# A change to a kernel

A Trainium2 kernel in raw Bass. Each change is traced through the code before it is run; then its result is given, and at the end why.

## The inputs

The reference program's inputs, by name, type and shape:

~~~text
x: float32 [4, 256, 128]
ctx_1024: float32 [4, 1601, 128]
mask_Bx1xSxS2_if1: int32 [4, 1, 256, 1601]
L0_xattn_Wqkv: float32 [384, 128]
L0_xattn_Wout: float32 [128, 128]
L0_xattn_b_out: float32 [128]
L0_xattn_Wgate: float32 [128, 128]
L0_xattn_b_gate: float32 [128]
L0_xattn_gamma: float32 [128]
L0_xattn_beta: float32 [128]
L0_ffn_weight: float32 [128, 128]
L0_ffn_aux_weight1: float32 [128, 128]
L0_ffn_aux_weight2: float32 [128, 128]
L0_ffn_bias: float32 [128]
L1_xattn_wq: float32 [128, 128]
L1_xattn_bq: float32 [128]
L1_xattn_wk: float32 [128, 128]
L1_xattn_bk: float32 [128]
L1_xattn_wv: float32 [128, 128]
L1_xattn_bv: float32 [128]
L1_xattn_wo: float32 [128, 128]
L1_xattn_bo: float32 [128]
L1_ffn_gate_W: float32 [128, 8]
L1_ffn_gate_b: float32 [8]
L1_ffn_expert_W: float32 [8, 128, 128]
L1_ffn_expert_b: float32 [8, 128]
~~~

## The kernel

This version passes the check below. Parts that the changes do not touch are left out, as marked.

~~~python
from contextlib import ExitStack, contextmanager
import concourse.bass as bass
from concourse import mybir
import numpy as np
NB, SQ, SK, D = 4, 256, 1601, 128
H, HD = 16, 8
E = 8
NT = NB * SQ
KT = (SK + 127) // 128
LAST = SK - 128 * (KT - 1)
SKP = 128 * KT
HG = 4
NG = H // HG
BASIS, WIN = 128, 13
TERMS = [(0, 0), (0, 1), (1, 0), (1, 1), (0, 2), (2, 0)]
BIAS_ROWS = WIN * len(TERMS)
SHIFT_ROW = BIAS_ROWS
HEAD_ROW = BIAS_ROWS + 2
ROWS = HEAD_ROW + HD * len(TERMS)
VC = HD + 1
# ... lines 21 to 27 left out
AX = mybir.AxisListType
# ... lines 29 to 31 left out
COLS = [(c, min(512, SK - c)) for c in range(0, SK, 512)]
@contextmanager
def stage(nc, G):
    used = []
    def sem(name):
        used.append(nc.alloc_semaphore(name=name))
        return used[-1]
    G["sem"] = sem
# ... lines 40 to 225 stand in the diff
        sq = ctx.enter_context(nc.sbuf_tensor(f"ln_sq_{tag}", [128, NT], F32))
        sems = [G["sem"](f"{n}_{tag}") for n in
                ("ln_mean", "ln_centred", "ln_squared", "ln_var", "ln_dev", "ln_rstd", "ln_normed", "ln_done")]
        mean, centred, squared, var, dev, rstd, normed, done = sems
        block = ctx.enter_context(nc.Block())
# ... lines 231 to 233 left out
        def _(pe):
            for n in range(2):
                last = pe.matmul(ps[:, n, :], ones_mean[:], src[:, 512 * n:512 * n + 512], start=True, stop=True)
            last.then_inc(mean, 1)
            pe.wait_ge(squared, 1)
            for n in range(2):
                last = pe.matmul(ps[:, 2 + n, :], ones_mean[:], sq[:, 512 * n:512 * n + 512], start=True, stop=True)
            last.then_inc(var, 1)
        @block.scalar
        def _(act):
            act.wait_ge(var, 1)
            act.activation(sq[:], var_ps, ACT.Sqrt, bias=G["eps"][:, 0:1]).then_inc(dev, 1)
# ... lines 246 to 258 left out
def prepare_queries(nc, G, layer, xn):
    ps = G["ps"]
    with ExitStack() as ctx:
        def sb(name, shape, dt=F32):
            return ctx.enter_context(nc.sbuf_tensor(f"{name}{layer}", shape, dt))
        def sem(name):
            return G["sem"](f"{name}{layer}")
# ... lines 266 to 269 left out
        w_in, q_ready, qc, qs, q_full, hi, rest, mid, lo, stored = (sem(n) for n in
            ("qw_in", "q_ready", "q_cos", "q_sin", "q_fulls", "q_hi", "q_rest", "q_mid", "q_lo", "q_stored"))
        if layer == 0:
            wqs = sb("wqs", [128, 128])
            rc = sb("q_cos_t", [128, SQ])
            rs = sb("q_sin_t", [128, SQ])
            loads = [(wq, G["L0_wq"]), (wqs, G["L0_wq_swap"]), (rc, G["q_cos"]), (rs, G["q_sin"])]
        else:
            bq = sb("bq", [128, 1])
            loads = [(wq, G["L1_wq"]), (bq, G["L1_bq"])]
        block = ctx.enter_context(nc.Block())
        @block.sync
        def _(sp):
            for dst, src in loads:
                sp.dma_start(dst[:], src).then_inc(w_in, 16)
# ... lines 285 to 290 stand in the diff
            for n in range(2):
                last = pe.matmul(ps[:, n, :], wq[:], xn[:, 512 * n:512 * n + 512], start=True, stop=True)
                if layer == 0:
                    last = pe.matmul(ps[:, 2 + n, :], wqs[:], xn[:, 512 * n:512 * n + 512], start=True, stop=True)
            last.then_inc(q_ready, 1)
        @block.vector
        def _(dve):
            dve.wait_ge(w_in, 16 * len(loads))
# ... lines 299 to 320 left out
def attention(nc, G, layer, att):
    ps, kst, qst, checks = G["ps"], G["k_side"], G["q_side"], G["checks"]
    bias = layer == 0
    QS = 2 if bias else 1
    with ExitStack() as ctx:
        def sb(name, shape, dt=F32):
            return ctx.enter_context(nc.sbuf_tensor(f"{name}{layer}", shape, dt))
        def sem(name):
            return G["sem"](f"{name}_{layer}")
# ... lines 330 to 338 left out
        (k_in, q_in, v_in, v_tile, sampled, sample_used, max_turned, shift_ready,
         shift_in, scores_ready, probs_ready, probs_used, acc_ready, acc_copied, picked, den_ready,
         den_below, den_inside, all_inside, batch_done, init, v_slot_free, slot_free) = (sem(n) for n in (
            "k_in", "q_in", "v_in", "v_tile", "sampled", "sample_used", "max_turned", "shift_ready",
            "shift_in", "scores_ready", "probs_ready", "probs_used", "acc_ready", "acc_copied", "picked", "den_ready",
            "den_below", "den_inside", "all_inside", "batch_done", "init", "v_slot_free", "slot_free"))
        if bias:
            gq = sb("bias_q", [BIAS_ROWS, KT, SQ], BF16)
# ... lines 347 to 353 stand in the diff
        @block.sync
        def _(sp):
            def load_k(b, slot):
                kd = G["k_dram"][layer, b].rearrange("(h d) s k -> d s h k", d=HD)
                for n, (_, kpart) in enumerate(TERMS):
                    r = HEAD_ROW + HD * n
                    sp.dma_start(kst[r:r + HD, slot, :, 0:SK], kd[:, kpart, :, :]).then_inc(k_in, 16)
            def load_q(b, slot):
                src = G["q_dram"][layer].rearrange("(h d) s (b n) -> d s b h n", d=HD, n=SQ)
# ... lines 363 to 373 left out
            def load_mask(b):
                for c in range(2 if bias else 0):
                    sp.wait_ge(mask_seen, 2 * b + c + 1)
                    sp.dma_start(mask_q[:], G["mask"][b, 128 * c:128 * c + 128]).then_inc(mask_in, 16)
            sp.wait_ge(init, n_init)
            if bias:
                sp.dma_start(gq[:], G["bias_q"]).then_inc(const_in, 16)
            load_q(0, 0)
            load_k(0, 0)
# ... lines 383 to 389 stand in the diff
                load_q(b + 1, (b + 1) % 2)
                sp.wait_ge(k_in, 16 * len(TERMS) * (b + 1))
# ... lines 392 to 397 stand in the diff
        def _(pool):
            pool.memset(vfix[:].rearrange("p s h c -> p (s h c)"), 0.0).then_inc(init, 1)
            pool.memset(zeros[:], 0.0).then_inc(init, 1)
            pool.wait_ge(init, n_init)
# ... lines 402 to 430 left out
        def _(pe):
# ... lines 432 to 539 left out
            clear_sums()
            with pe.Fori(0, NB - 1) as b:
                batch(b, False)
# ... lines 543 to 551 stand in the diff
            if bias:
                dve.sem_inc(mask_seen, 1)
                dve.sem_inc(bias_rows, 1)
# ... lines 555 to 629 left out
    ps, checks = G["ps"], G["checks"]
# ... lines 631 to 633 left out
        least_ready, turned, lowest_ready = (G["sem"](f"{n}{layer}") for n in ("least_ready", "least_turned", "lowest_ready"))
        block = ctx.enter_context(nc.Block())
        @block.tensor
        def _(pe):
            pe.wait_ge(least_ready, 1)
            pe.transpose(ps[0:1, 0, 0:128], least[:], G["ident"][:]).then_inc(turned, 1)
        @block.vector
        def _(dve):
            dve.tensor_reduce(least[:], checks[:, cols[0]:cols[1]], AX.X, ALU.min).then_inc(least_ready, 1)
            dve.wait_ge(turned, 1)
            dve.tensor_reduce(lowest[:], ps[0:1, 0, 0:128], AX.X, ALU.min).then_inc(lowest_ready, 1)
            dve.wait_ge(lowest_ready, 1)
            dve.tensor_scalar(G["redo"][:], lowest[:], 0.5, None, ALU.is_lt)
def attention_full_maximum(nc, G, layer, att):
    ps = G["ps"]
    bias = layer == 0
    QS = 2 if bias else 1
    with ExitStack() as ctx:
        def sb(name, shape, dt=F32):
            return ctx.enter_context(nc.sbuf_tensor(f"{name}_redo{layer}", shape, dt))
        def sem(name):
            return G["sem"](f"{name}_redo_{layer}")
        kst, qst = G["k_side"], G["q_side"]
# ... lines 657 to 664 left out
        num = sb("num", [128, SQ])
# ... lines 666 to 671 left out
        if bias:
            gq = sb("bias_q", [BIAS_ROWS, KT, SQ], BF16)
            bias_rows = sem("bias_rows")
        else:
            mk = sb("mask_keys", [128, KT, SQ], I32)
            mk01 = mk[:].bitcast(F32)
            spare = qst[:, 2:4].rearrange("p s h n -> p (s h n)")
            mq, mqn = (spare.bitcast(t)[:, 0:2 * SK].rearrange("p (c k) -> p c k", k=SK) for t in (I32, F32))
# ... lines 680 to 686 stand in the diff
        n_init = 4
        TB = KT * NG
        block = ctx.enter_context(nc.Block())
        @block.sync
        def _(sp):
            with sp.If(sp.value_load(G["redo"][0:1, 0:1], min_val=0, max_val=1) > 0):
# ... lines 693 to 700 left out
                def batch(b, prefetch):
                    sp.wait_ge(batch_done, b + 1)
                    for n, (qpart, _) in enumerate(TERMS):
                        r = HEAD_ROW + HD * n
                        for s in range(QS):
                            src = G["q_dram"][layer].rearrange("(h d) s (b n) -> d s b h n", d=HD, n=SQ)[:, qpart, b]
# ... lines 707 to 765 left out
        def _(pe):
            with pe.If(pe.value_load(G["redo"][0:1, 0:1], min_val=0, max_val=1) > 0):
# ... lines 768 to 813 left out
                with pe.Fori(0, NB) as b:
# ... lines 815 to 850 left out
                    for k in range(2):
                        for g in range(NG):
# ... lines 853 to 859 stand in the diff
        def _(dve):
            with dve.If(dve.value_load(G["redo"][0:1, 0:1], min_val=0, max_val=1) > 0):
                dve.memset(qst[0:HEAD_ROW, 1].rearrange("p h n -> p (h n)"), 0.0).then_inc(init, 1)
                dve.memset(mx[:].rearrange("p c h -> p (c h)"), 0.0).then_inc(init, 1)
                dve.wait_ge(init, n_init)
                dve.sem_inc(max_done, 2)
                dve.sem_inc(batch_done, 1)
                if bias:
                    dve.wait_ge(const_in, 16)
                with dve.Fori(0, NB) as b:
# ... lines 870 to 915 left out
                    else:
                        def mask(t, g, rows=128):
# ... lines 918 to 921 left out
                            dve.tensor_tensor(pr, pr, m, ALU.mult).then_inc(probs_masked, 1)
                        with dve.Fori(0, KT - 1) as t:
                            for g in range(NG):
# ... lines 925 to 930 stand in the diff
                        dve.reciprocal(rden[:], ps[:, 7, 0:SQ]).then_inc(den_ready, 1)
                        dve.wait_ge(den_ready, b + 1)
                        dve.tensor_tensor(dst, ps[:, 6, 0:SQ], rden[:], ALU.mult).then_inc(batch_done, 1)
                    else:
                        dve.tensor_copy(num[:], ps[:, 6, 0:SQ]).then_inc(num_ready, 1)
# ... lines 936 to 943 stand in the diff
                        dve.reciprocal(rden[:], rden[:]).then_inc(den_ready, 1)
                        dve.wait_ge(den_ready, 2 * b + 2)
                        dve.wait_ge(num_fixed, b + 1)
                        dve.tensor_tensor(dst, num[:], rden[:], ALU.mult).then_inc(batch_done, 1)
def linear(pe, ps, bank, w, x):
    for n in range(2):
        last = pe.matmul(ps[:, bank + n, :], w, x[:, 512 * n:512 * n + 512], start=True, stop=True)
    return last
def gate_output(nc, G, x, xn, att):
    ps = G["ps"]
    with ExitStack() as ctx:
# ... lines 955 to 959 left out
        w_in, o_ps, o_ready, z_ps, e_ready, e1, nb_ready, gate, diff, gated, plus = (
            G["sem"](n) for n in
            ("wo_in", "o_ps", "o_ready", "z_ps", "exp_ready", "exp_plus_one", "nb_ready", "gate_ready", "diff_ready",
             "gated", "residual_added"))
        block = ctx.enter_context(nc.Block())
        @block.sync
        def _(sp):
            sp.dma_start(w[:], G["L0_w_out_gate"]).then_inc(w_in, 16)
            sp.dma_start(bb[:], G["L0_b_out_gate"]).then_inc(w_in, 16)
        @block.tensor
        def _(pe):
            pe.wait_ge(w_in, 32)
            linear(pe, ps, 0, w[:, 0, :], att).then_inc(o_ps, 1)
            pe.wait_ge(o_ready, 1)
            linear(pe, ps, 2, w[:, 1, :], o).then_inc(z_ps, 1)
        @block.scalar
        def _(act):
            act.wait_ge(z_ps, 1)
            act.wait_ge(nb_ready, 1)
            act.activation(g[:], ps[:, 2:4, :].rearrange("p a n -> p (a n)"), ACT.Exp, bias=nb[:, 0:1], scale=-1.0)\
                .then_inc(e_ready, 1)
# ... lines 981 to 1001 left out
def three_linear_tanh(nc, G, x, xn):
    ps = G["ps"]
    with ExitStack() as ctx:
# ... lines 1005 to 1007 left out
        w_in, prod, hidden, tanh_done = (G["sem"](n) for n in ("wf_in", "prod", "hidden", "tanh"))
        block = ctx.enter_context(nc.Block())
        @block.sync
        def _(sp):
# ... lines 1012 to 1017 stand in the diff
            for n in range(3):
                if n:
                    pe.wait_ge(hidden, n)
                linear(pe, ps, 2 * n, w[:, n, :], h[n - 1] if n else xn).then_inc(prod, 1)
        @block.scalar
        def _(act):
            act.wait_ge(w_in, 64)
            act.wait_ge(prod, 3)
            act.activation(h[2][:], ps[:, 4:6, :].rearrange("p a n -> p (a n)"), ACT.Tanh, bias=bb[:, 0:1])\
                .then_inc(tanh_done, 1)
        @block.vector
        def _(dve):
            for n in range(2):
                dve.wait_ge(prod, n + 1)
                dve.tensor_copy(h[n][:], ps[:, 2 * n:2 * n + 2, :].rearrange("p a n -> p (a n)")).then_inc(hidden, 1)
            dve.wait_ge(tanh_done, 1)
            dve.tensor_tensor(x[:], x[:], h[2][:], ALU.add)
def project_output(nc, G, x, att):
    ps = G["ps"]
# ... lines 1037 to 1039 left out
        w_in, v_full, prod, added = (G["sem"](n) for n in ("w1_in", "v_full", "o1_ps", "added"))
        block = ctx.enter_context(nc.Block())
        @block.sync
        def _(sp):
            sp.dma_start(w[:], G["L1_wo"]).then_inc(w_in, 16)
            sp.dma_start(bb[:], G["L1_bvo"]).then_inc(w_in, 16)
        @block.tensor
        def _(pe):
            pe.wait_ge(w_in, 32)
            pe.wait_ge(v_full, 1)
            linear(pe, ps, 0, w[:], att).then_inc(prod, 1)
        @block.vector
        def _(dve):
            dve.wait_ge(w_in, 32)
            dve.tensor_scalar(att[:], att[:], bb[:, 0:1], None, ALU.add).then_inc(v_full, 1)
            dve.wait_ge(prod, 1)
            dve.scalar_tensor_tensor(out=x[:], in0=ps[:, 0:2, :].rearrange("p a n -> p (a n)"), scalar=bb[:, 1:2],
                                     in1=x[:], op0=ALU.add, op1=ALU.add)
def experts(nc, G, x, xn):
    ps = G["ps"]
    TT = NT // 128
    with ExitStack() as ctx:
        def sb(name, shape, dt=F32):
            return ctx.enter_context(nc.sbuf_tensor(name, shape, dt))
        def sem(name):
            return G["sem"](name)
        gw = sb("gate_w", [128, E])
        gb = sb("gate_b", [1, E])
# ... lines 1068 to 1080 left out
        w_in, gs_ps, ct_ps, ct_sb, yp, yd, base_ps, done, out_sem = (sem(n) for n in (
            "we_in", "gate_ps", "comb_turned", "comb_t_ready", "expert_ps", "expert_used", "base_ps", "y_done", "out_done"))
        step = sem("gate_step")
        exp_ready = sem("gate_exp")
        block = ctx.enter_context(nc.Block())
        @block.sync
        def _(sp):
            for dst, src in ((gw, G["gate_w"]), (gb, G["gate_b"]), (ew, G["expert_w"]), (eb, G["expert_b"]),
                             (tri, G["lower_index"])):
                sp.dma_start(dst[:], src).then_inc(w_in, 16)
            sp.wait_ge(done, TT)
            sp.dma_start(G["out"].rearrange("(t p) d -> p t d", p=128), y[:]).then_inc(out_sem, 16)
            sp.wait_ge(out_sem, 16)
# ... lines 1094 to 1116 left out
        def _(act):
            act.wait_ge(step, 3)
            act.activation(pr[:], s[:], ACT.Exp).then_inc(exp_ready, 1)
# ... lines 1120 to 1171 left out
def program(nc, G):
    with ExitStack() as ctx:
        def sb(name, shape, dt=F32):
            return ctx.enter_context(nc.sbuf_tensor(name, shape, dt))
        G["ps"] = ctx.enter_context(nc.psum_tensor("ps", [128, 8, 512], F32))
# ... lines 1177 to 1183 stand in the diff
        G["k_side"] = sb("k_side", [ROWS, 2, H, SKP], BF16)
        G["q_side"] = sb("q_side", [ROWS, 4, H, SQ], BF16)
        G["checks"] = sb("checks", [128, 4 * NB])
        G["redo"] = sb("redo", [1, 1], I32)
        with stage(nc, G):
            loaded = G["sem"]("loaded")
            with nc.Block() as block:
                @block.sync
                def _(sp):
                    for dst, src in ((ident, G["ident_in"]), (pick, G["pick_in"]), (x, G["x_t"]), (gb0, G["L0_gb"])):
                        sp.dma_start(dst[:], src).then_inc(loaded, 16)
                    sp.wait_ge(loaded, 64)
                @block.vector
                def _(dve):
                    dve.memset(G["ones_mean"][:], 1.0 / D)
                    dve.memset(G["ones_row"][:], 1.0)
                    dve.memset(G["eps"][:], 1e-5)
        G["ident"], G["pick"] = ident, pick
# ... lines 1202 to 1210 stand in the diff
            run(prepare_queries, 0, xq)
        run(attention, 0, att)
        run(decide, 0)
# ... lines 1214 to 1225 left out
def shape_constants():
# ... lines 1227 to 1235 left out
        at = (np.arange(n) + 0.5) * BASIS / n - 0.5
# ... lines 1237 to 1244 left out
    bias_k = np.zeros((BIAS_ROWS, SKP), np.uint16)
    gp, rp = parts(gq), parts(rk)
    for t in range(KT):
        k0, k1 = 128 * t, min(128 * t + 128, SK)
# ... lines 1249 to 1259 left out
    scale = HD ** -0.5
# ... lines 1261 to 1273 left out
    }
def lay_out(v):
    swap = np.arange(D).reshape(H, 2, HD // 2)[:, ::-1].reshape(D)
# ... lines 1277 to 1283 stand in the diff
        "L0_gb": np.concatenate([col(v["L0_xattn_gamma"]), col(v["L0_xattn_beta"])], 1),
        "L0_w_out_gate": np.stack([v["L0_xattn_Wout"].T, v["L0_xattn_Wgate"].T], 1),
        "L0_b_out_gate": np.concatenate([col(v["L0_xattn_b_out"]), col(v["L0_xattn_b_gate"])], 1),
# ... lines 1287 to 1294 left out
def kernel(**inputs):
# ... lines 1296 to 1300 left out
    G = {k: nc.dram_tensor(f"in_{k}", a.shape, mybir.dt.from_np(a.dtype), kind="ExternalInput").ap()
         for k, a in arrays.items()}
    for k in ("bias_q", "bias_k", "ones_rows", "zero_row"):
        G[k] = G[k].bitcast(BF16)
    G["out"] = nc.dram_tensor("out", (NT, D), F32, kind="ExternalOutput").ap()
    G["k_dram"] = nc.dram_tensor("k_scratch", (2, NB, 128, 3, SK), BF16).ap()
    G["q_dram"] = nc.dram_tensor("q_scratch", (2, 128, 3, NT), BF16).ap()
    G["v_dram"] = nc.dram_tensor("v_scratch", (2, NB, 128, KT, H, VC), F32).ap()
# ... lines 1309 to 1311 left out
~~~

## The check

Each version is built for the chip and then run in the instruction-level simulator with its race detector on. The run must end, and the outputs must be finite and agree with the reference within bounds. A version can fail by a data race, a semaphore race, a deadlock, NaN or inf, wrong values, a read of memory that it has not written, or a refusal by the build. The simulator fills memory that was never written with NaN and refuses most reads of bytes that still belong to an earlier tile.

## Change 1, to the kernel above

~~~diff
--- before.py
+++ after.py
@@ -40,186 +40,304 @@
     yield
     nc.clear_and_free_semaphores(used)
     nc.all_engine_barrier()
-def set_up_key_side(nc, G):
-    kst = G["k_side"]
-    pads_zero, rows_in = (G["sem"](n) for n in ("pads_zero", "rows_in"))
-    with nc.Block() as block:
-        @block.gpsimd
-        def _(pool):
-            for s in range(2):
-                pool.memset(kst[64:ROWS, s, :, SK:SKP], 0.0).then_inc(pads_zero, 1)
+def prepare_keys(nc, G):
+    ps = G["ps"]
+    CT = [(0, 4), (4, 7), (7, 10), (10, KT)]
+    NC = len(CT)
+    CK = [(128 * t0, min(128 * t1, SK)) for t0, t1 in CT]
+    T_BANK, K1_BANK, V0_BANK, V1_BANK = 0, 1, 2, 3
+    K0_BANK, K0S_BANK = (4, 6), (5, 7)
+    with ExitStack() as ctx:
+        def sb(name, shape, dt=F32):
+            return ctx.enter_context(nc.sbuf_tensor(name, shape, dt))
+        def sem(name):
+            return G["sem"](name)
+        kst, qst = G["k_side"], G["q_side"]
+        tok = sb("ctx_tokens", [128, KT, D])
+        ct = sb("ctx_turned", [128, SK])
+        cn = sb("ctx_normed", [128, 2, 512])
+        stats = sb("row_stats", [128, KT, 6])
+        mv = sb("mean_var", [128, KT, 2])
+        rstd = sb("rstd", [128, KT])
+        k0 = sb("k0", [128, 2, 512])
+        kp0 = sb("k0_parts", [128, 2, 3, 512], BF16)
+        k1 = sb("k1", [128, 2, 512])
+        kp1 = sb("k1_parts", [128, 2, 3, 512], BF16)
+        v0 = sb("v0", [128, 2, 4, H, VC])
+        v1 = sb("v1", [128, 2, 4, H, VC])
+        w = {n: sb(f"w_{n}", [128, 128]) for n in ("L0_wk", "L0_wk_swap", "L0_wv", "L1_wk", "L1_wv")}
+        gb = sb("gb", [128, 2])
+        bk = sb("bk", [128, 1])
+        tables = qst[:, 0:2].rearrange("p s h n -> p (s h n)").bitcast(F32)
+        rc, rs = tables[:, 0:SK], tables[:, SK:2 * SK]
+        loads = [(w[n], G[n]) for n in w] + [(gb, G["L0_gb"]), (bk, G["L1_bk"]), (rc, G["k_cos"]), (rs, G["k_sin"])]
+        tok_in, ct_in = ([sem(f"{a}_in{n}") for n in range(NC)] for a in ("tok", "ct"))
+        k0_stored, k1_stored, v0_stored, v1_stored = ([sem(f"{a}_stored{s}") for s in range(2)]
+                                                      for a in ("k0", "k1", "v0", "v1"))
+        (w_in, init, stats_ready, var_ready, dev_ready, rstd_ready, normed, turned, cn_ready, k1_ready, k1_taken,
+         v1_ready, v1_copied, k0_ready, k0_cos, k0_sin, v0_ready, v0_copied, k0_full, hi0, rest0, mid0, lo0,
+         rest1, mid1, lo1, stats_seen, rstd_seen, rows_in, tail_clear,
+         tokens_free, turned_free, v0_leaves, k0_leaves) = (sem(n) for n in (
+            "w_in", "init", "stats_ready", "var_ready", "dev_ready", "rstd_ready", "normed", "turned", "cn_ready",
+            "k1_ready", "k1_taken", "v1_ready", "v1_copied", "k0_ready", "k0_cos", "k0_sin", "v0_ready", "v0_copied",
+            "k0_full", "hi0", "rest0", "mid0", "lo0", "rest1", "mid1", "lo1", "stats_seen", "rstd_seen", "rows_in", "tail_clear",
+            "tokens_free", "turned_free", "v0_leaves", "k0_leaves"))
+        n_init = 7
+        block = ctx.enter_context(nc.Block())
+        def rows_of(t):
+            return LAST if t == KT - 1 else 128
         @block.sync
         def _(sp):
-            sp.wait_ge(pads_zero, 2)
+            def load_tokens(b, n):
+                t0, t1 = CT[n]
+                full = t1 if t1 < KT else KT - 1
+                sp.dma_start(tok[:, t0:full, :], G["ctx"][b, 128 * t0:128 * full].rearrange("(t p) d -> p t d", p=128))\
+                  .then_inc(tok_in[n], 16)
+                if t1 == KT:
+                    sp.dma_start(tok[0:LAST, KT - 1, :], G["ctx"][b, SK - LAST:SK]).then_inc(tok_in[n], 16)
+            def load_turned(b, n):
+                sp.dma_start(ct[:, CK[n][0]:CK[n][1]], G["ctx_t"][b, :, CK[n][0]:CK[n][1]]).then_inc(ct_in[n], 16)
+            def chunk(b, n, is_last):
+                c, s = NC * b + n, n % 2
+                (t0, t1), (k_0, k_1) = CT[n], CK[n]
+                if not is_last:
+                    sp.wait_ge(turned, c + 1)
+                    sp.sem_inc(tokens_free, 1)
+                    load_tokens(b + 1, n)
+                sp.wait_ge(v1_copied, c + 2)
+                sp.sem_inc(turned_free, 1)
+                sp.dma_start(G["v_dram"][1, b, :, t0:t1], v1[:, s, 0:t1 - t0]).then_inc(v1_stored[s], 16)
+                if not is_last:
+                    load_turned(b + 1, n)
+                sp.wait_ge(v0_copied, c + 2)
+                sp.sem_inc(v0_leaves, 1)
+                sp.dma_start(G["v_dram"][0, b, :, t0:t1], v0[:, s, 0:t1 - t0]).then_inc(v0_stored[s], 16)
+                sp.wait_ge(lo1, c + 3)
+                sp.dma_start(G["k_dram"][1, b, :, :, k_0:k_1], kp1[:, s, :, 0:k_1 - k_0]).then_inc(k1_stored[s], 16)
+                sp.wait_ge(lo0, c + 2)
+                sp.sem_inc(k0_leaves, 1)
+                sp.dma_start(G["k_dram"][0, b, :, :, k_0:k_1], kp0[:, s, :, 0:k_1 - k_0]).then_inc(k0_stored[s], 16)
             for s in range(2):
-                sp.dma_start(kst[0:BIAS_ROWS, s, 0, :], G["bias_k"]).then_inc(rows_in, 16)
-                sp.dma_start(kst[SHIFT_ROW:HEAD_ROW, s, :, :], G["ones_rows"]).then_inc(rows_in, 16)
+                for stored in (k0_stored, k1_stored, v0_stored, v1_stored):
+                    sp.sem_inc(stored[s], 16)
+            sp.wait_ge(tail_clear, 1)
+            load_tokens(0, 0)
+            load_turned(0, 0)
+            for dst, src in loads:
+                sp.dma_start(dst[:, :], src).then_inc(w_in, 16)
+            for n in range(1, NC):
+                load_tokens(0, n)
+                load_turned(0, n)
+            with sp.Fori(0, NB - 1) as b:
+                for n in range(NC):
+                    chunk(b, n, False)
+            for n in range(NC):
+                chunk(NB - 1, n, True)
+            for s in range(2):
+                for stored in (k0_stored, k1_stored, v0_stored, v1_stored):
+                    sp.wait_ge(stored[s], 16 * (NB * NC // 2 + 1))
             sp.wait_ge(rows_in, 64)
-        @block.vector
-        def _(dve):
-            dve.wait_ge(rows_in, 64)
-            for s in range(2):
-                dve.tensor_copy(kst[0:BIAS_ROWS, s, 1:H, :],
-                                kst[0:BIAS_ROWS, s, 0:1, :].broadcast_to((BIAS_ROWS, H - 1, SKP)))
-def prepare_keys(nc, G, layer):
-    ps, ones_mean = G["ps"], G["ones_mean"]
-    norm = layer == 0
-    with ExitStack() as ctx:
-        def sb(name, shape, dt=F32):
-            return ctx.enter_context(nc.sbuf_tensor(f"{name}{layer}", shape, dt))
-        def sem(name):
-            return G["sem"](f"{name}{layer}")
-        c = sb("ctx_t", [128, SK])
-        a = sb("work_a", [128, SK])
-        b_ = sb("work_b", [128, SK])
-        kp = sb("k_parts", [128, 3, SK], BF16)
-        v = sb("v_out", [128, KT, H, VC])
-        wk = sb("wk", [128, 128])
-        wv = sb("wv", [128, 128])
-        csum = sb("csum", [128, 1])
-        w_in, c_in, mean_ready, centred, squared, var_ready = (sem(n) for n in
-            ("w_in", "c_in", "mean_ready", "centred", "squared", "var_ready"))
-        dev_ready, rstd_ready, normed, c_ready, k_ready, kc_ready, ks_ready = (sem(n) for n in
-            ("dev_ready", "rstd_ready", "normed", "c_ready", "k_ready", "kc_ready", "ks_ready"))
-        k_full, hi_ready, rest1, mid_ready, lo_ready, v_ready, v_copied, k_stored, v_stored, v_ones, csum_ready, vsum_ready, vsum_copied = (
-            sem(n) for n in ("k_full", "hi_ready", "rest1", "mid_ready", "lo_ready", "v_ready", "v_copied",
-                             "k_stored", "v_stored", "v_ones", "csum_ready", "vsum_ready", "vsum_copied"))
-        if norm:
-            wks = sb("wks", [128, 128])
-            gb = sb("gb", [128, 2])
-            rc = sb("rope_c", [128, SK])
-            rs = sb("rope_s", [128, SK])
-            loads = [(wk, G["L0_wk"]), (wks, G["L0_wk_swap"]), (wv, G["L0_wv"]), (gb, G["L0_gb"]),
-                     (rc, G["k_cos"]), (rs, G["k_sin"])]
-        else:
-            bk = sb("bk", [128, 1])
-            loads = [(wk, G["L1_wk"]), (wv, G["L1_wv"]), (bk, G["L1_bk"])]
-        cn = a if norm else c
-        block = ctx.enter_context(nc.Block())
-        @block.sync
-        def _(sp):
-            sp.sem_inc(k_stored, 16)
-            sp.sem_inc(v_stored, 16)
-            for dst, src in loads:
-                sp.dma_start(dst[:], src).then_inc(w_in, 16)
-            with sp.Fori(0, NB) as i:
-                sp.wait_ge(v_ready, i + 1)
-                if not norm:
-                    sp.wait_ge(csum_ready, i + 1)
-                sp.dma_start(c[:], G["ctx_t"][i]).then_inc(c_in, 16)
-                sp.wait_ge(lo_ready, i + 1)
-                sp.dma_start(G["k_dram"][layer, i], kp[:]).then_inc(k_stored, 16)
-                sp.wait_ge(v_copied, i * 4 + 8)
-                sp.dma_start(G["v_dram"][layer, i], v[:]).then_inc(v_stored, 16)
-            sp.wait_ge(k_stored, 16 * (NB + 1))
-            sp.wait_ge(v_stored, 16 * (NB + 1))
         @block.tensor
         def _(pe):
-            pe.sem_inc(v_ready, 1)
-            pe.sem_inc(vsum_ready, 1)
+            for free in (v0_ready,):
+                pe.sem_inc(free, 1)
             pe.wait_ge(w_in, 16 * len(loads))
-            with pe.Fori(0, NB) as i:
-                if norm:
-                    pe.wait_ge(c_in, 16 * i + 16)
-                    pe.wait_ge(kc_ready, i + 1)
-                    pe.wait_ge(v_copied, 4 * i + 4)
-                    for n, (c0, w) in enumerate(COLS):
-                        last = pe.matmul(ps[:, n, 0:w], ones_mean[:], c[:, c0:c0 + w], start=True, stop=True)
-                    last.then_inc(mean_ready, 1)
-                    pe.wait_ge(squared, i + 1)
-                    pe.wait_ge(ks_ready, i + 1)
-                    for n, (c0, w) in enumerate(COLS):
-                        last = pe.matmul(ps[:, 4 + n, 0:w], ones_mean[:], b_[:, c0:c0 + w], start=True, stop=True)
-                    last.then_inc(var_ready, 1)
-                    pe.wait_ge(c_ready, i + 1)
-                    for n, (c0, w) in enumerate(COLS):
-                        pe.matmul(ps[:, n, 0:w], wk[:], cn[:, c0:c0 + w], start=True, stop=True)
-                    for n, (c0, w) in enumerate(COLS):
-                        last = pe.matmul(ps[:, 4 + n, 0:w], wks[:], cn[:, c0:c0 + w], start=True, stop=True)
-                    last.then_inc(k_ready, 1)
-                else:
-                    pe.wait_ge(c_in, 16 * i + 16)
-                    pe.wait_ge(v_copied, 4 * i + 4)
-                    for n, (c0, w) in enumerate(COLS):
-                        last = pe.matmul(ps[:, n, 0:w], wk[:], cn[:, c0:c0 + w], start=True, stop=True)
-                    last.then_inc(k_ready, 1)
-                    pe.wait_ge(csum_ready, i + 2)
-                    pe.wait_ge(vsum_copied, i + 1)
-                    pe.matmul(ps[:, 4, 0:1], wv[:], csum[:], start=True, stop=True).then_inc(vsum_ready, 1)
-                pe.wait_ge(kc_ready, i + 2)
-                for t in range(KT):
-                    w = min(128, SK - 128 * t)
-                    last = pe.matmul(ps[0:w, t // 4, t % 4 * 128:t % 4 * 128 + 128], cn[:, t * 128:t * 128 + w],
-                                     wv[:], start=True, stop=True)
-                last.then_inc(v_ready, 1)
+            def turn(b, n):
+                c = NC * b + n
+                n = n % NC
+                t0, t1 = CT[n]
+                pe.wait_ge(normed, c + 1)
+                if not (isinstance(c, int) and c == 0):
+                    pe.wait_ge(cn_ready, c)
+                for t in range(t0, t1):
+                    r = rows_of(t)
+                    last = pe.transpose(ps[:, T_BANK, 128 * (t - t0):128 * (t - t0) + r], tok[0:r, t, :],
+                                        G["ident"][0:r, 0:r])
+                last.then_inc(turned, 1)
+            def key_product(bank, weights, x, width):
+                return pe.matmul(ps[:, bank, 0:width], w[weights][:], x, start=True, stop=True)
+            def value_product(bank, weights, x, n):
+                t0, t1 = CT[n]
+                for t in range(t0, t1):
+                    r, at = rows_of(t), 128 * (t - t0)
+                    last = pe.matmul(ps[0:r, bank, at:at + 128], x[:, at:at + r], w[weights][:], start=True, stop=True)
+                return last
+            def chunk(b, n, is_last):
+                c, s = NC * b + n, n % 2
+                k_0, k_1 = CK[n]
+                if not (is_last and n == NC - 1):
+                    turn(b, n + 1)
+                pe.wait_ge(ct_in[n], 16 * (b + 1))
+                pe.wait_ge(k1_taken, c + 1)
+                key_product(K1_BANK, "L1_wk", ct[:, k_0:k_1], k_1 - k_0).then_inc(k1_ready, 1)
+                pe.wait_ge(v1_copied, c + 1)
+                value_product(V1_BANK, "L1_wv", ct[:, k_0:k_1], n).then_inc(v1_ready, 1)
+                pe.wait_ge(cn_ready, c + 1)
+                pe.wait_ge(k0_sin, c + 1)
+                key_product(K0_BANK[s], "L0_wk", cn[:, s, 0:k_1 - k_0], k_1 - k_0)
+                key_product(K0S_BANK[s], "L0_wk_swap", cn[:, s, 0:k_1 - k_0], k_1 - k_0).then_inc(k0_ready, 1)
+                pe.wait_ge(v0_copied, c + 1)
+                value_product(V0_BANK, "L0_wv", cn[:, s, :], n).then_inc(v0_ready, 1)
+            turn(0, 0)
+            with pe.Fori(0, NB - 1) as b:
+                for n in range(NC):
+                    chunk(b, n, False)
+            for n in range(NC):
+                chunk(NB - 1, n, True)
         @block.scalar
         def _(act):
             act.preload_act_table(ACT.Sqrt)
-            act.sem_inc(v_copied, 4)
-            with act.Fori(0, NB) as i:
-                if norm:
-                    act.wait_ge(centred, i + 1)
-                    act.wait_ge(k_full, i + 1)
-                    act.activation(b_[:], a[:], ACT.Square).then_inc(squared, 1)
-                    act.wait_ge(var_ready, i + 1)
-                    act.wait_ge(squared, i + 1)
-                    act.activation(b_[:], ps[:, 4:8, :].rearrange("p a n -> p (a n)")[:, 0:SK], ACT.Sqrt,
-                                   bias=G["eps"][:, 0:1]).then_inc(dev_ready, 1)
-                act.wait_ge(v_ready, i + 2)
-                act.wait_ge(v_stored, 16 * i + 16)
-                act.wait_ge(v_ones, 1)
-                for n in range(4):
-                    t0, t1 = 4 * n, min(4 * n + 4, KT)
-                    w = 128 if t1 < KT else LAST
-                    act.activation(v[0:w, t0:t1, :, 0:HD],
-                                   ps[0:w, n, 0:128 * (t1 - t0)].rearrange("p (t h d) -> p t h d", h=H, d=HD),
-                                   ACT.Copy).then_inc(v_copied, 1)
+            for free in (v0_copied, v1_copied, k1_taken):
+                act.sem_inc(free, 1)
+            act.wait_ge(init, n_init)
+            act.wait_ge(ct_in[NC - 1], 16)
+            for s in range(2):
+                act.dma_start(kst[0:BIAS_ROWS, s, :, :],
+                              G["bias_k"].unsqueeze(1).broadcast_to((BIAS_ROWS, H, SKP))).then_inc(rows_in, 16)
+                act.dma_start(kst[SHIFT_ROW:HEAD_ROW, s, :, :], G["ones_rows"]).then_inc(rows_in, 16)
+            act.wait_ge(w_in, 16 * len(loads))
+            def deviation(c, n):
+                t0, t1 = CT[n]
+                act.wait_ge(stats_ready, c + 1)
+                act.activation(rstd[:, t0:t1], mv[:, t0:t1, 1], ACT.Sqrt, bias=G["eps"][:, 0:1]).then_inc(dev_ready, 1)
+            def scale_shift(c, n):
+                k_0, k_1 = CK[n]
+                act.wait_ge(turned, c + 1)
+                act.wait_ge(v0_ready, c)
+                act.activation(cn[:, n % 2, 0:k_1 - k_0], ps[:, T_BANK, 0:k_1 - k_0], ACT.Identity,
+                               scale=gb[:, 0:1], bias=gb[:, 1:2]).then_inc(cn_ready, 1)
+            def copy_values(c, n, v, bank, ready, stored, copied):
+                b2 = n // 2
+                act.wait_ge(ready, c)
+                t0, t1 = CT[n]
+                for a0, a1 in ((t0, t1),) if t1 < KT else ((t0, t1 - 1), (t1 - 1, t1)):
+                    r = rows_of(a1 - 1)
+                    src = ps[0:r, bank, 128 * (a0 - t0):128 * (a1 - t0)].rearrange("p (t h d) -> p t h d", h=H, d=HD)
+                    last = act.activation(v[0:r, n % 2, a0 - t0:a1 - t0, :, 0:HD], src, ACT.Copy)
+                last.then_inc(copied, 1)
+            def chunk(b, n, is_last):
+                c, s = NC * b + n, n % 2
+                wd = CK[n][1] - CK[n][0]
+                if n == 0 or not is_last:
+                    deviation(c + NC - 1, (n + NC - 1) % NC)
+                if not (is_last and n == NC - 1):
+                    scale_shift(c + 1, (n + 1) % NC)
+                free = 16 * (NC // 2 * b + n // 2 + 1)
+                act.wait_ge(k1_ready, c + 1)
+                act.wait_ge(lo1, c + 1)
+                act.wait_ge(k1_stored[s], free)
+                act.activation(k1[:, s, 0:wd], ps[:, K1_BANK, 0:wd], ACT.Identity, bias=bk[:, 0:1])
+                act.activation(kp1[:, s, 0, 0:wd], ps[:, K1_BANK, 0:wd], ACT.Identity, bias=bk[:, 0:1]).then_inc(k1_taken, 1)
+                act.wait_ge(v1_stored[s], free)
+                copy_values(c + 1, n, v1, V1_BANK, v1_ready, v1_stored, v1_copied)
+                act.wait_ge(v0_stored[s], free)
+                copy_values(c + 2, n, v0, V0_BANK, v0_ready, v0_stored, v0_copied)
+                act.wait_ge(rest1, c + 1)
+                act.activation(kp1[:, s, 1, 0:wd], k1[:, s, 0:wd], ACT.Copy).then_inc(mid1, 1)
+            for n in range(NC - 1):
+                deviation(n, n)
+            scale_shift_first = CK[0][1]
+            act.wait_ge(turned, 1)
+            act.activation(cn[:, 0, 0:scale_shift_first], ps[:, T_BANK, 0:scale_shift_first], ACT.Identity,
+                           scale=gb[:, 0:1], bias=gb[:, 1:2]).then_inc(cn_ready, 1)
+            with act.Fori(0, NB - 1) as b:
+                for n in range(NC):
+                    chunk(b, n, False)
+            for n in range(NC):
+                chunk(NB - 1, n, True)
         @block.gpsimd
         def _(pool):
-            pool.memset(v[:].rearrange("p t h c -> p (t h c)"), 1.0).then_inc(v_ones, 1)
+            pool.memset(tok[:, KT - 1, :], 0.0).then_inc(tail_clear, 1)
+            for s in range(2):
+                for v in (v0, v1):
+                    pool.memset(v[:, s].rearrange("p t h c -> p (t h c)"), 1.0).then_inc(init, 1)
+            pool.memset(mv[:].rearrange("p t s -> p (t s)"), 1.0).then_inc(init, 1)
+            for s in range(2):
+                pool.wait_ge(init, 5 + s)
+                pool.memset(kst[64:ROWS, s, :, SK:SKP], 0.0).then_inc(init, 1)
+            pool.sem_inc(lo1, 2)
+            pool.wait_ge(init, n_init)
+            def normalise(c, n):
+                t0, t1 = CT[n]
+                pool.wait_ge(rstd_ready, c + 1)
+                pool.sem_inc(rstd_seen, 1)
+                for t in range(t0, t1):
+                    last = pool.tensor_scalar(tok[:, t, :], tok[:, t, :], mv[:, t, 0:1], rstd[:, t:t + 1],
+                                              ALU.subtract, ALU.mult)
+                last.then_inc(normed, 1)
+            def chunk(b, n, is_last):
+                c, s = NC * b + n, n % 2
+                wd = CK[n][1] - CK[n][0]
+                pool.wait_ge(k1_taken, c + 2)
+                pool.tensor_tensor(k1[:, s, 0:wd], k1[:, s, 0:wd], kp1[:, s, 0, 0:wd], ALU.subtract).then_inc(rest1, 1)
+                if n == 0 or not is_last:
+                    normalise(c + NC - 1, (n + NC - 1) % NC)
+                pool.wait_ge(mid1, c + 1)
+                pool.tensor_tensor(kp1[:, s, 2, 0:wd], k1[:, s, 0:wd], kp1[:, s, 1, 0:wd], ALU.subtract).then_inc(lo1, 1)
+            for n in range(NC - 1):
+                normalise(n, n)
+            with pool.Fori(0, NB - 1) as b:
+                for n in range(NC):
+                    chunk(b, n, False)
+            for n in range(NC):
+                chunk(NB - 1, n, True)
         @block.vector
         def _(dve):
-            for free in (csum_ready, kc_ready, ks_ready, vsum_copied, k_full):
-                dve.sem_inc(free, 1)
-            flat = ps[:, 0:4, :].rearrange("p a n -> p (a n)")[:, 0:SK]
-            flat2 = ps[:, 4:8, :].rearrange("p a n -> p (a n)")[:, 0:SK]
-            dve.wait_ge(w_in, 16 * len(loads))
-            with dve.Fori(0, NB) as i:
-                if norm:
-                    dve.wait_ge(mean_ready, i + 1)
-                    dve.tensor_tensor(a[:], c[:], flat, ALU.subtract).then_inc(centred, 1)
-                    dve.wait_ge(dev_ready, i + 1)
-                    dve.reciprocal(b_[:], b_[:]).then_inc(rstd_ready, 1)
-                    dve.wait_ge(rstd_ready, i + 1)
-                    dve.wait_ge(centred, i + 1)
-                    dve.tensor_tensor(a[:], a[:], b_[:], ALU.mult).then_inc(normed, 1)
-                    dve.wait_ge(normed, i + 1)
-                    dve.tensor_scalar(a[:], a[:], gb[:, 0:1], gb[:, 1:2], ALU.mult, ALU.add).then_inc(c_ready, 1)
-                    dve.wait_ge(k_ready, i + 1)
-                    dve.tensor_tensor(c[:], flat, rc[:], ALU.mult).then_inc(kc_ready, 1)
-                    dve.tensor_tensor(b_[:], flat2, rs[:], ALU.mult).then_inc(ks_ready, 1)
-                    dve.wait_ge(kc_ready, i + 2)
-                    dve.wait_ge(ks_ready, i + 2)
-                    dve.tensor_tensor(b_[:], b_[:], c[:], ALU.add).then_inc(k_full, 1)
-                else:
-                    dve.wait_ge(c_in, 16 * i + 16)
-                    dve.wait_ge(vsum_ready, i + 1)
-                    dve.tensor_reduce(csum[:], c[:], AX.X, ALU.add).then_inc(csum_ready, 1)
-                    dve.wait_ge(k_ready, i + 1)
-                    dve.tensor_scalar(b_[:], flat, bk[:, 0:1], None, ALU.add).then_inc(kc_ready, 1)
-                    dve.wait_ge(vsum_ready, i + 2)
-                    dve.tensor_copy(G["vsum"][:, bass.ds(i, 1)], ps[:, 4, 0:1]).then_inc(vsum_copied, 1)
-                    dve.wait_ge(kc_ready, i + 2)
-                if norm:
-                    dve.wait_ge(k_full, i + 2)
-                dve.wait_ge(k_stored, 16 * i + 16)
-                dve.tensor_copy(kp[:, 0, :], b_[:]).then_inc(hi_ready, 1)
-                dve.wait_ge(hi_ready, i + 1)
-                dve.tensor_tensor(b_[:], b_[:], kp[:, 0, :], ALU.subtract).then_inc(rest1, 1)
-                dve.wait_ge(rest1, i + 1)
-                dve.tensor_copy(kp[:, 1, :], b_[:]).then_inc(mid_ready, 1)
-                dve.wait_ge(mid_ready, i + 1)
-                dve.tensor_tensor(kp[:, 2, :], b_[:], kp[:, 1, :], ALU.subtract).then_inc(lo_ready, 1)
+            dve.sem_inc(k0_sin, 2)
+            dve.sem_inc(lo0, 1)
+            dve.wait_ge(init, n_init)
+            def row_stats(b, c, n, refill):
+                t0, t1 = CT[n]
+                dve.wait_ge(tok_in[n], (32 if t1 == KT else 16) * (b + 1))
+                for t in range(t0, t1):
+                    r = rows_of(t)
+                    dve.bn_stats(stats[0:r, t, :], tok[0:r, t, :]).then_inc(var_ready, 1)
+                if refill:
+                    dve.wait_ge(normed, c - NC + 1)
+                dve.wait_ge(var_ready, KT * b + t1)
+                dve.sem_inc(stats_seen, 1)
+                for t in range(t0, t1):
+                    r = rows_of(t)
+                    last = dve.bn_aggr(mv[0:r, t, :], stats[0:r, t, :])
+                last.then_inc(stats_ready, 1)
+            def reciprocal(c, n):
+                t0, t1 = CT[n]
+                dve.wait_ge(dev_ready, c + 1)
+                dve.reciprocal(rstd[:, t0:t1], rstd[:, t0:t1]).then_inc(rstd_ready, 1)
+            def chunk(b, n, is_last):
+                c, s = NC * b + n, n % 2
+                k_0, k_1 = CK[n]
+                wd = k_1 - k_0
+                a, a2 = k0[:, 0, 0:wd], k0[:, 1, 0:wd]
+                dve.wait_ge(k0_ready, c + 1)
+                dve.wait_ge(lo0, c + 1)
+                dve.tensor_tensor(a, ps[:, K0_BANK[s], 0:wd], rc[:, k_0:k_1], ALU.mult).then_inc(k0_cos, 1)
+                dve.tensor_tensor(a2, ps[:, K0S_BANK[s], 0:wd], rs[:, k_0:k_1], ALU.mult).then_inc(k0_sin, 1)
+                dve.wait_ge(k0_cos, c + 1)
+                dve.wait_ge(k0_sin, c + 3)
+                dve.tensor_tensor(a, a, a2, ALU.add).then_inc(k0_full, 1)
+                dve.wait_ge(k0_full, c + 1)
+                dve.wait_ge(k0_stored[s], 16 * (NC // 2 * b + n // 2 + 1))
+                dve.tensor_copy(kp0[:, s, 0, 0:wd], a).then_inc(hi0, 1)
+                dve.wait_ge(hi0, c + 1)
+                dve.tensor_tensor(a, a, kp0[:, s, 0, 0:wd], ALU.subtract).then_inc(rest0, 1)
+                dve.wait_ge(rest0, c + 1)
+                dve.tensor_copy(kp0[:, s, 1, 0:wd], a).then_inc(mid0, 1)
+                dve.wait_ge(mid0, c + 1)
+                dve.tensor_tensor(kp0[:, s, 2, 0:wd], a, kp0[:, s, 1, 0:wd], ALU.subtract).then_inc(lo0, 1)
+                if n == 0 or not is_last:
+                    reciprocal(c + NC - 1, (n + NC - 1) % NC)
+                if not is_last:
+                    row_stats(b + 1, c + NC, n, True)
+            for n in range(NC):
+                row_stats(0, n, n, False)
+                if n < NC - 1:
+                    reciprocal(n, n)
+            with dve.Fori(0, NB - 1) as b:
+                for n in range(NC):
+                    chunk(b, n, False)
+            for n in range(NC):
+                chunk(NB - 1, n, True)
 def layer_norm_x(nc, G, tag, src, dst, affine=None):
     ps, ones_mean = G["ps"], G["ones_mean"]
     with ExitStack() as ctx:
@@ -285,6 +403,10 @@
             sp.wait_ge(lo, 1)
             sp.dma_start(G["q_dram"][layer], qp[:]).then_inc(stored, 16)
             sp.wait_ge(stored, 16)
+        @block.gpsimd
+        def _(pool):
+            if layer == 0:
+                pool.memset(G["q_side"][64:96].rearrange("p s h n -> p (s h n)").bitcast(F32), 0.0)
         @block.tensor
         def _(pe):
             pe.wait_ge(w_in, 16 * len(loads))
@@ -347,7 +469,7 @@
             mask_q = sb("mask_q", [128, SK], I32)
             const_in, first_rows, bias_rows, mask_in, mask_seen = (
                 sem(n) for n in ("const_in", "first_rows", "bias_rows", "mask_in", "mask_seen"))
-        n_init = 3
+        n_init = 2
         TB = KT * NG
         Q_LOADS = len(TERMS) * QS + 1
         block = ctx.enter_context(nc.Block())
@@ -383,7 +505,6 @@
             load_v(0, 0)
             load_shift(0, 0)
             with sp.Fori(0, NB - 1) as b:
-                load_mask(b)
                 sp.wait_ge(acc_ready, b + 1)
                 sp.sem_inc(slot_free, 1)
                 sp.wait_ge(q_in, 16 * Q_LOADS * (b + 1))
@@ -392,6 +513,7 @@
                 load_k(b + 1, (b + 1) % 2)
                 sp.wait_ge(v_in, 16 * (b + 1))
                 load_v(b + 1, (b + 1) % 2)
+                load_mask(b)
                 load_shift(b + 1, (b + 1) % 2)
             load_mask(NB - 1)
         @block.gpsimd
@@ -543,9 +665,6 @@
             batch(NB - 1, True)
         @block.vector
         def _(dve):
-            for s in range(2 * QS):
-                m = dve.memset(qst[0:HEAD_ROW, s * (2 // QS)].rearrange("p h n -> p (h n)").bitcast(F32), 0.0)
-            m.then_inc(init, 1)
             dve.wait_ge(init, n_init)
             dve.sem_inc(sample_used, 2)
             dve.sem_inc(batch_done, 1)
@@ -680,7 +799,9 @@
             junk = sb("masked_scores", [128, SK], BF16)
             anyf = sb("any_f", [1, SQ])
             one = sb("one_max", [128, 1])
-            one_ready = sem("one_ready")
+            vsum = sb("v_sum", [1, D])
+            one_ready, vsum_turned, vsum_ready = sem("one_ready"), sem("vsum_turned"), sem("vsum_ready")
+            ones_mean = G["ones_mean"]
             mask_in, mask_ready, any_ready, none_ready, neg_ready, neg_done, any_turned, any_bc, num_ready, den_fixed, num_fixed = (
                 sem(n) for n in ("mask_in", "mask_ready", "any_ready", "none_ready", "neg_ready", "neg_done",
                                  "any_turned", "any_bc", "num_ready", "den_fixed", "num_fixed"))
@@ -853,7 +974,14 @@
                             last = pe.matmul(ps[:, 6 + k, 0:SQ], G["pick"][:, k, g, :], oacc[:, g * SQ:(g + 1) * SQ],
                                              start=g == 0, stop=g == NG - 1)
                     if not bias:
+                        for t in range(KT):
+                            rows = 128 if t < KT - 1 else LAST
+                            last = pe.matmul(ps[0:1, 3, 0:D], ones_mean[0:rows, 0:1], v[0:rows, t, :, 0:HD],
+                                             start=t == 0, stop=t == KT - 1)
+                        last.then_inc(vsum_turned, 1)
                         pe.wait_ge(any_turned, b + 1)
+                        pe.wait_ge(vsum_ready, b + 1)
+                        pe.matmul(ps[:, 3, SQ:2 * SQ], vsum[:], anyf[:], start=True, stop=True)
                         last = pe.matmul(ps[:, 2, 0:SQ], G["ones_row"][:], anyf[:], start=True, stop=True)
                     last.then_inc(picked, 1)
         @block.vector
@@ -925,6 +1053,9 @@
                                 mask(t, g)
                         for g in range(NG):
                             mask(KT - 1, g, LAST)
+                    if not bias:
+                        dve.wait_ge(vsum_turned, b + 1)
+                        dve.tensor_scalar(vsum[:], ps[0:1, 3, 0:D], float(D), None, ALU.mult).then_inc(vsum_ready, 1)
                     dve.wait_ge(picked, b + 1)
                     dst = att[:, bass.ds(b * SQ, SQ)]
                     if bias:
@@ -936,8 +1067,7 @@
                         dve.tensor_copy(rden[:], ps[:, 7, 0:SQ]).then_inc(den_ready, 1)
                         dve.wait_ge(num_ready, b + 1)
                         dve.wait_ge(den_ready, 2 * b + 1)
-                        dve.scalar_tensor_tensor(out=num[:], in0=ps[:, 2, 0:SQ], scalar=G["vsum"][:, bass.ds(b, 1)], in1=num[:],
-                                                 op0=ALU.mult, op1=ALU.add).then_inc(num_fixed, 1)
+                        dve.tensor_tensor(num[:], num[:], ps[:, 3, SQ:2 * SQ], ALU.add).then_inc(num_fixed, 1)
                         dve.scalar_tensor_tensor(out=rden[:], in0=ps[:, 2, 0:SQ], scalar=float(SK), in1=rden[:],
                                                  op0=ALU.mult, op1=ALU.add).then_inc(den_fixed, 1)
                         dve.wait_ge(den_fixed, b + 1)
@@ -1012,6 +1142,10 @@
             for n in range(3):
                 sp.dma_start(w[:, n, :], G["L0_ffn"][n]).then_inc(w_in, 16)
             sp.dma_start(bb[:], G["L0_ffn_bias"]).then_inc(w_in, 16)
+        @block.gpsimd
+        def _(pool):
+            for s in range(0, 4, 2):
+                pool.memset(G["q_side"][0:HEAD_ROW, s].rearrange("p h n -> p (h n)").bitcast(F32), 0.0)
         @block.tensor
         def _(pe):
             pe.wait_ge(w_in, 64)
@@ -1177,7 +1311,6 @@
         G["ones_mean"] = sb("ones_mean", [128, 128])
         G["ones_row"] = sb("ones_row", [1, 128])
         G["eps"] = sb("eps", [128, 1])
-        G["vsum"] = sb("vsum", [128, NB])
         ident, pick, x, xn, att = (sb("ident", [128, 128]), sb("pick", [128, 2, NG, 128]), sb("x", [128, NT]),
                                    sb("xn", [128, NT]), sb("att", [128, NT]))
         gb0 = sb("gamma_beta", [128, 2])
@@ -1202,9 +1335,7 @@
         def run(part, *args):
             with stage(nc, G):
                 part(nc, G, *args)
-        run(set_up_key_side)
-        run(prepare_keys, 0)
-        run(prepare_keys, 1)
+        run(prepare_keys)
         run(layer_norm_x, "a", x, xn)
         with nc.sbuf_tensor("q_input", [128, NT], F32) as xq:
             run(layer_norm_x, "b", xn, xq, gb0)
@@ -1277,7 +1408,7 @@
     wqkv = v["L0_xattn_Wqkv"]
     col = lambda a: a.reshape(-1, 1)
     return {
-        "x_t": v["x"].reshape(NT, D).T, "ctx_t": v["ctx_1024"].transpose(0, 2, 1),
+        "x_t": v["x"].reshape(NT, D).T, "ctx": v["ctx_1024"], "ctx_t": v["ctx_1024"].transpose(0, 2, 1),
         "mask": v["mask_Bx1xSxS2_if1"][:, 0], "mask_t": v["mask_Bx1xSxS2_if1"][:, 0].transpose(0, 2, 1),
         "L0_wq": wqkv[:D].T, "L0_wq_swap": wqkv[:D][swap].T, "L0_wk": wqkv[D:2 * D].T,
         "L0_wk_swap": wqkv[D:2 * D][swap].T, "L0_wv": wqkv[2 * D:].T,
~~~

### Trace

1. Hunks in order.
- `set_up_key_side` and the per-layer `prepare_keys` go. One `prepare_keys` takes all eight PSUM banks, rope tables inside `q_side`, and about fifty semaphores.
- `prepare_queries` gains a Pool memset of `q_side[64:96]`.
- `attention`: `n_init` 3 to 2, `load_mask(b)` moved, DVE memsets of `qst` removed.
- Redo: `vsum` becomes a [1, D] tile made from `v` in bank 3, with `vsum_turned` and `vsum_ready`.
- `three_linear_tanh` gains Pool memsets of `q_side[0:80]`, slots 0 and 2.
- `G["vsum"]` goes, the run list shrinks, and input `ctx` is added.

2. Space. Program tensors: k_side 2·16·1664·2 = 106496, q_side 32768, checks 64, redo 4, ones_mean 512, ones_row 512, eps 4, ident 512, pick 4096, x/xn/att 12288, gamma_beta 8, together 157264. Stage: tok 6656, ct 6404, cn 4096, stats 312, mv 104, rstd 52, k0 4096, kp0 6144, k1 4096, kp1 6144, v0 and v1 9216, weights 2560, gb and bk 12, together 49892. The sum is 207156 against about 212800. The old layer-0 stage held 19212 + 9606 + 7488 + 1536 + 12808 and more, about 50.7 KB, so the peak of this stage even falls.

3. Tables. `tables` covers 2·16·256 bf16 = 4096 fp32 per partition, and 2·SK = 3202 fit. ROWS = 80 + 48 = 128, so all partitions exist. DVE reads `rc` without waiting on `w_in`; it waits `k0_ready`, raised by PE after `pe.wait_ge(w_in, 16 * len(loads))`. Closed.

4. Chunks are 512, 384, 384 and 321 columns. Tile 12 is 65 rows at local column 256, ending at 321. Each product stays inside one 2 KiB bank.

5. Statistics. `bn_stats` waits `tok_in[n]`: 16(b+1), or 32(b+1) for chunk 3 with its two loads. `var_ready` is waited at 13b + t1, every tile of the chunk. `mv` rows 65..127 of tile 12 are never aggregated; does `normalise` read NaN there? `pool.memset(mv...1.0)` and the memset of `tok[:, KT - 1, :]` fill them, and `tail_clear` orders the latter before the load. They stay finite, and transposes take only `tok[0:r]`.

6. Refilling statistics. In chunk c the call is `row_stats(b + 1, c + NC, n, True)`, waiting normed ≥ c+1, so Pool has read the old mean and deviation. ACT overwrites `rstd` only after `stats_ready`, which follows that wait. `tok` is reloaded after turned ≥ c+1, so both Pool's write and PE's read are over.

7. Transpose bank 0. `turn` of chunk c waits normed c+1 and cn_ready c, so c earlier drains are finished. ACT's `scale_shift(c+1)` waits turned c+2 and v0_ready c+1. With the initial 1, the latter means value product c−1 has finished, which frees `cn` slot (c+1)%2. Key products of that chunk precede it in PE's program order, and the Trainium skill (TensorE page) says matmuls complete in that order.

8. K1 and V banks. PE waits k1_taken c+1 (initial 1): chunk c−1 drained. ACT waits lo1 c+1 (initial 2): Pool is through chunk c−2, so `k1[:, s]` is free, and `k1_stored[s]` frees `kp1`. Pool waits k1_taken c+2, ACT waits rest1 c+1, Pool waits mid1 c+1. V1 is waited at v1_ready c+1; V0 at c+2 because `pe.sem_inc(free, 1)` started it at 1. Both are right.

9. K0. PE waits k0_sin c+1 with an initial 2, meaning chunk c−2 was read; banks 4/5 and 6/7 alternate. DVE waits k0_cos c+1 and k0_sin c+3, then each split step waits for its predecessor. The single `k0` pair is guarded by lo0 c+1 with its initial 1.

10. Stores. SP waits v1_copied c+2, v0_copied c+2, lo1 c+3, lo0 c+2, each "chunk c finished". Slot semaphores start at 16 and gain 16 per store. The consumer at b=1, n=2 waits 16·(2+1+1) = 64, that is three stores in that slot. The next store cannot be issued before that wait, so no later increment can fill in. The final wait is 16·(8+1) = 144, matching eight stores. `ct` reload follows v1_copied c+2, after both raw products.

11. Deadlock question. ACT chunk c first wants stats_ready c+4. At c=0 the prologue gives 4; at c=1, DVE chunk 0's `row_stats` gives the fifth, needing normed 1 and tokens reloaded after turned 1. DVE chunk 0's `reciprocal(3)` needs dev_ready 4, from ACT's first act in chunk 0. Pool chunk 0 then normalises 3, which PE wants only at `turn` in chunk 2. A middle trip, c=6: SP's token load follows lo0 7 and lo1 8, both from chunk 5, neither needing DVE chunk 6. Last batch: c=12 handles deviation, reciprocal and normalise of 15; c=15 skips `turn`. No cycle.

12. V padding. Slot 1, local tile 2 holds tile 6 from chunk 1 and then 65 rows of tile 12, so rows 65..127 are stale instead of 1.0. Old padding of 1.0 would also have corrupted any sum that used it, so a correct reader had to exclude those rows or weight them by zero; values stay finite.

13. Key-side rows. `memset(kst[64:ROWS, s, :, SK:SKP])` overlaps the `bias_k` DMA on rows 64..79. ACT waits init 7 (4 + 1 + 2) first. Four ACT DMAs bring rows_in to 64, which SP awaits. A broadcast source may repeat, as the Trainium skill's DMA page says.

14. Query side. Rows 64..95 are zeroed in every slot for layer 0, covering shift rows 78 and 79. Rows 0..63 hold tables or nothing. Does attention read them first? Its bias rows span 0..77 and change with the key tile through `gq`, with `first_rows` and `bias_rows` semaphores; the writing lines are left out. For layer 1, slots 0 and 2 rows 0..79 are zeroed in `three_linear_tanh`, the slots the removed loop used at QS=1. Init now has two Pool increments, equal to 2.

15. `load_mask(b)` sits behind acc_ready, k and v. Its waits on mask_seen are unchanged; the DVE lines using the mask are left out. The second half still needs the first consumed, as before, and now K and V loads no longer queue behind it.

16. Redo. `ones_mean` is 1/128, and `float(D)` restores the sum. Row 0 of bank 3 is read before `vsum_ready`, which PE awaits before writing columns 256..511. The outer product gives vsum[d]·any[q], the old term. DVE's add has one PSUM input. Earlier bank-3 readers are left out.

17. Weighing. Every printed count closes. Riskiest is the first read of `q_side` rows 0..63 in layer 0, resting partly on unseen bias copies; in the printed code the shift rows close through `G["q_side"][64:96]`. Next is the mask move. The forecast is a pass.

Verdict before the run: it passes the check (chance of passing: 77 in 100).

### Result

The version passed the check.

## Why change 1 passed

A near version failed with a data race:

~~~text
RaceCondition: Serialization hazard (Pool instruction with Q7 core 0 writing SBUF partitions 64-79 then Pool instruction with Q7 core 4 writing SBUF partitions 64-79): the earlier instruction is Pool instruction #5 and engine Pool is only synchronized with Pool instructions through #4 when the current instruction issues; two Q7 cores both reading, or both writing, the same 16 SBUF partitions at the same time can corrupt data and hang the Pool engine (seen on trn2 hardware). Make the Pool engine wait for the earlier instruction's completion before it issues the current one.
Earlier instruction:
[cut]
~~~

From that version to this one (the hunks that bear on the fault; 5 others are left out):

~~~diff
--- before.py
+++ after.py
@@ -241,9 +248,12 @@
         @block.gpsimd
         def _(pool):
+            pool.memset(tok[:, KT - 1, :], 0.0).then_inc(tail_clear, 1)
             for s in range(2):
-                pool.memset(kst[64:ROWS, s, :, SK:SKP], 0.0).then_inc(init, 1)
                 for v in (v0, v1):
                     pool.memset(v[:, s].rearrange("p t h c -> p (t h c)"), 1.0).then_inc(init, 1)
             pool.memset(mv[:].rearrange("p t s -> p (t s)"), 1.0).then_inc(init, 1)
+            for s in range(2):
+                pool.wait_ge(init, 5 + s)
+                pool.memset(kst[64:ROWS, s, :, SK:SKP], 0.0).then_inc(init, 1)
             pool.sem_inc(lo1, 2)
             pool.wait_ge(init, n_init)
~~~

The easiest place to break is Pool's setup in `prepare_keys`. `kst[64:ROWS, s, :, SK:SKP]` starts at partition 64, so Q7 core 0 writes 64-79. The memsets of `tok`, `v0`, `v1` and `mv` start at 0, so core 4 writes those partitions.

The near version interleaved the two kinds with no wait between them. Its message reports exactly this: core 0, then core 4, both writing 64-79. The listing is cut, so the pair is likely a `kst` memset followed by a memset of `v0`.

The passing version issues all the start-0 memsets first. `pool.wait_ge(init, 5 + s)` at s=0 waits for 5 increments, four from `v` and one from `mv`. The `tok` memset feeds `tail_clear` instead, but each core takes its instructions in order, so it is over too. After both `kst` memsets, `pool.wait_ge(init, n_init)` waits for 4 + 1 + 2 = 7 before `normalise` starts at partition 0.

The deciding rule comes from the message: two cores may not both write the same 16 partitions unless Pool waits between them. The GPSIMD page adds that consecutive Pool instructions are no barrier between cores. The other differing lines, the added `tok` memset and the five hunks left out, were not run alone.

On a chip. No chip run of this version is shown, and a pass in the simulator leaves that open.

The trace in hindsight. The pass was rightly forecast, but no step examined the hazard that the near version hit. Step 13 read init 7 only as ACT's guard before its DMAs, and step 5 treated the `tok` and `mv` memsets only as fills; neither compared start partitions on Pool. Steps 6 to 11 carried the forecast, and their semaphore counts recount correctly.

Step 13 is false in "overlaps the `bias_k` DMA on rows 64..79": BIAS_ROWS is 13·6 = 78, so that DMA meets the memset on rows 64..77, while rows 78 and 79 come from the `ones_rows` DMA.

Steps 14, 15 and 16 rested partly on left-out lines. The pass settles for the simulator the doubts about `q_side` rows 0..63, the mask move and, if that branch ran, bank 3.

To carry over. When a change places Pool compute instructions with different start partitions next to each other, work out which Q7 core touches each 16-partition group and check that Pool waits for the earlier instruction wherever the core changes.
